# A change to a kernel

A Trainium2 kernel in Tile. Each change is traced through the code before it is run; then its result is given, and at the end why.

## The inputs

From the reference program:

~~~python
kernel_name = 'mk_gnn_resnorm_d1_gnn_r8_608c05'
~~~

The reference program's inputs, by name, type and shape:

~~~text
x: float32 [6250, 256]
src: int32 [200000]
dst: int32 [200000]
L0_gnn_W_gc: float32 [256, 256]
L0_gnn_b_gc: float32 [256]
L0_gnn_W_res: float32 [256, 256]
L0_gnn_b_res: float32 [256]
L0_gnn_Wg: float32 [256, 64]
L0_gnn_bg: float32 [64]
L0_gnn_w1: float32 [64, 256, 512]
L0_gnn_b1: float32 [64, 512]
L0_gnn_w2: float32 [64, 512, 256]
L0_gnn_b2: float32 [64, 256]
L0_gnn_gamma: float32 [256]
L0_gnn_beta: float32 [256]
~~~

## The kernel

This version passes the check below. Parts that the changes do not touch are left out, as marked.

~~~python
from contextlib import ExitStack
import concourse.bass as bass
import concourse.tile as tile
from concourse import mybir
from concourse.bass import ds
from concourse.masks import make_identity
from concourse._compat import with_exitstack
F32 = mybir.dt.float32
F32R = mybir.dt.float32r
BF16 = mybir.dt.bfloat16
FP16 = mybir.dt.float16
I32 = mybir.dt.int32
# ... lines 13 to 16 left out
PSUM = bass.MemoryType.PSUM
# ... lines 18 to 23 left out
TP = 125
NT = N // TP
D = 256
# ... lines 27 to 32 left out
NGR = 1568
# ... lines 34 to 99 left out
GD = GATHER[0][0]
# ... lines 101 to 104 left out
LG = -(-GD // 32) * 32
# ... lines 106 to 110 left out
def gnn_moe_kernel(ctx, tc, x_in, src, dst, bases, nexts, firsts, parts, lasts, W_gc, b_gc, W_res, b_res, Wg, bg, w1, b1, w2, b2,
                   gamma, beta, out):
    nc = tc.nc
    V, S, G, T = nc.vector, nc.scalar, nc.gpsimd, nc.tensor
    def floor_div(o, v, by):
        V.tensor_scalar(o, v, 1.0 / by, 0.5 / by - 0.5, op0=ALU.mult, op1=ALU.add)
        V.tensor_scalar(o, o, MAGIC, MAGIC, op0=ALU.add, op1=ALU.subtract)
# ... lines 118 to 134 left out
    mis_dram = dram.tile([128, NGR], F32, name="mis_dram")
    y_dram = dram.tile([2 * N + 128 * COLS, D], F32, name="y_dram")
    const = ctx.enter_context(tc.tile_pool(name="const", bufs=1))
    ident = const.tile([128, 128], F32, name="ident")
    make_identity(nc, ident)
    iota_f = const.tile([128, 128], F32, name="iota_f")
    G.iota(iota_f, pattern=[[1, 128]], base=0, channel_multiplier=0,
           allow_small_or_imprecise_dtypes=True)
    iota_h = const.tile([128, 512], FP16, name="iota_h")
    for k in range(4):
        V.tensor_scalar(iota_h[:, k * 128:(k + 1) * 128], iota_f, float(k * 128), None, op0=ALU.add)
    iota_2 = const.tile([128, 128, 2], BF16, name="iota_2")
    V.tensor_copy(iota_2, iota_f[:, :, None].to_broadcast([128, 128, 2]))
    pidx = const.tile([128, 1], F32, name="pidx")
    G.iota(pidx, pattern=[[0, 1]], base=0, channel_multiplier=1,
           allow_small_or_imprecise_dtypes=True)
    upto_b = const.tile([128, 128], BF16, name="upto_b")
    V.tensor_scalar(upto_b, iota_f, pidx, -1.0, op0=ALU.is_gt, op1=ALU.add)
# ... lines 153 to 161 left out
    with tc.tile_pool(name="edges", bufs=1) as ep, ExitStack() as later:
        srcg = ep.tile([128, NGR - GD], I32, name="srcg")
        nc.scalar.dma_start(out=srcg, in_=src[:, GD:])
        key = ep.tile([128, GD], F32, name="key")
        keyg = ep.tile([128, NGR - GD], FP16, name="keyg")
        lo_b = ep.tile([128, LG], BF16, name="lo_b")
# ... lines 168 to 171 left out
        shift = ep.tile([128, NC + 1], F32, name="shift")
        okd = ep.tile([128, 1], F32, name="okd")
        s_out = ep.tile([TP, NT], F32, name="s_out")
        some = ep.tile([1, 1], I32, name="some")
        redo = ep.tile([1, 1], I32, name="redo")
        def pairs(t, c0, n, m):
            return t[:, c0:c0 + n].rearrange("p (c r) -> p c r", r=2)[:, :, None, :] \
                .to_broadcast([128, n // 2, m, 2])
        def hot_pairs(o, t, c0, n, m):
            V.tensor_tensor(o, pairs(t, c0, n, m),
                            iota_2[:, None, :m, :].to_broadcast([128, n // 2, m, 2]), ALU.is_equal)
        hrow = ep.tile([TP, NT, 2 * D + 2], F32R, name="hrow")
        manual = later.enter_context(ExitStack())
        manual.enter_context(tc.manual_schedule())
        with tc.tile_pool(name="deg", bufs=1) as dp, tc.tile_pool(name="hot", bufs=2) as hp, \
                tc.tile_pool(name="ld", bufs=2) as ld, \
                tc.tile_pool(name="ps_deg", bufs=1, space=PSUM) as ps_deg, \
                tc.tile_pool(name="ps_a", bufs=2, space=PSUM) as ps_a:
            srcf = dp.tile([128, NGR], F32, name="srcf", tag="a")
            HEAD = 128
            srci = dp.tile([128, HEAD], I32, name="srci")
            nc.sync.dma_start(out=srci, in_=src[:, :HEAD])
            G.dma_start(out=srcf[:, HEAD:], in_=src[:, HEAD:])
            first = dp.tile([128, NC], F32, name="first")
            G.dma_start(out=first, in_=firsts.to_broadcast([128, NC]))
            G.dma_start(out=key[:, :GD], in_=bases.to_broadcast([128, GD]))
            part = dp.tile([128, 2, ND], F32, name="part")
            G.dma_start(out=part, in_=parts.rearrange("p (k c) -> p k c", k=2))
            G.dma_start(out=okc, in_=lasts.to_broadcast([128, ND]))
            following = dp.tile([128, NGR], F32, name="following", tag="dst")
            G.dma_start(out=following[:, :GD], in_=nexts.to_broadcast([128, GD]))
            state = {}
            def load(t):
                if t < NT and t % 2 == 0:
                    state[t] = ld.tile([TP, 2, D], F32, name="f", bufs=3)
                    node_dma(nc.sync, True, state[t], node_rows(x_in, t, 2))
            wcat = dp.tile([128, 2, 2 * D], F32, name="wcat")
            load(0)
            for k, w in enumerate((W_gc, W_res)):
                nc.sync.dma_start(out=wcat[:, :, k * D:(k + 1) * D],
                                  in_=w.rearrange("(k p) d -> p k d", p=128))
            load(2)
            wide = dp.tile([128, GD], FP16, name="wide")
            upmost = dp.tile([128, GD], FP16, name="upmost")
            rows_w = dp.tile([128, 3, ND], F32, name="rows_w")
            a = 0
            for c, (g0, k, w, n) in enumerate(DENSE):
                if c == ND - 1 or DENSE[c + 1][2] != w:
                    G.memset(wide[:, DENSE[a][0]:g0 + k * n], float(w))
                    S.activation(rows_w[:, 0, a:c + 1], ones[:, a:c + 1], AF.Copy, scale=float(w - 1))
                    a = c + 1
            for c, (g0, k, w, n) in enumerate(DENSE):
                S.activation(rows_w[:, 2, c:c + 1], ones[:, c:c + 1], AF.Copy, scale=float(n - 1 + w))
            S.activation(rows_w[:, 1, :], rows_w[:, 0, :], AF.Copy, scale=-1.0, bias=float(WIN - 1))
            at_or_past = {}
            pos = dp.tile([128, ND], F32, name="pos")
            away = dp.tile([128, 2, ND], F32, name="away")
            bad = dp.tile([128, 1], F32, name="bad")
            pidx1 = dp.tile([128, 1], F32, name="pidx1")
            G.tensor_scalar(pidx1, pidx, 1.0, None, op0=ALU.add)
            zeros = dp.tile([128, D + 2], F32, name="zeros")
            G.memset(zeros, 0.0)
            G.memset(f32(hrow[:, :, 2 * D:2 * D + 1]), 1.0)
            G.memset(f32(hrow[:, :, 2 * D + 1:]), 0.0)
            nc.scalar.dma_start(out=bsum, in_=bcast_rows(b_gc, TP))
            bres = dp.tile([128, D], F32, name="bres", tag="some")[:TP]
            nc.scalar.dma_start(out=bres, in_=bcast_rows(b_res, TP))
            nc.scalar.dma_start(out=wgate, in_=Wg.rearrange("(k p) d -> p k d", p=128))
            nc.scalar.dma_start(out=bgate, in_=bcast_rows(bg, TP))
            G.tensor_tensor(bsum, bsum, bres, ALU.add)
            limits = dp.tile([1, 2, NC], F32, name="limits")
            for k, values in enumerate((LOW, HIGH)):
                c = 0
                while c < NC:
                    m = 1
                    while c + m < NC and values[c + m] == values[c]:
                        m += 1
                    G.memset(limits[:, k, c:c + m], float(values[c]))
                    c += m
            off_place = dp.tile([1, 1], F32, name="off_place")
# ... lines 252 to 263 stand in the diff
            neg = dp.tile([128, NC], F32, name="neg")
            def windows():
                V.tensor_scalar(first, first, float(N), None, op0=ALU.min)
                V.tensor_tensor_scan(run, ones[:, :NC], first, 0.0, op0=ALU.mult, op1=ALU.max)
                V.tensor_scalar(neg, run, -1.0, None, op0=ALU.mult)
                V.tensor_copy(base_i, run[0:1, :])
                V.tensor_tensor(limits[:, 0, :], limits[:, 0, :], run[0:1, :], ALU.is_gt)
                V.tensor_tensor(limits[:, 1, :], limits[:, 1, :], run[0:1, :], ALU.is_lt)
                V.tensor_reduce(off_place, limits.rearrange("p k c -> p (k c)"), AX.X, ALU.max)
                V.memset(shift, 0.0)
                V.tensor_sub(shift[:, 1:ND], run[:, :ND - 1], run[:, 1:ND])
                V.tensor_sub(shift[:, ND:NC], run[:, ND:NC], run[:, ND - 1:NC - 1])
                V.tensor_scalar(shift, shift, pidx, None, op0=ALU.add)
                V.tensor_add(spos, first[:, :ND], neg[:, :ND])
                V.scalar_tensor_tensor(pos, part[:, 0, :], pidx, first[:, :ND], op0=ALU.add, op1=ALU.subtract)
                V.tensor_sub(okc, okc, first[:, :ND])
                V.tensor_add(okc, okc, rows_w[:, 2, :])
                V.tensor_sub(part[:, 1, :], part[:, 1, :], part[:, 0, :])
                V.tensor_tensor(away[:, 0, :], part[:, 1, :], rows_w[:, 0, :], ALU.is_gt)
                V.tensor_scalar(away[:, 1, :], part[:, 1, :], 0.0, None, op0=ALU.is_lt)
                V.tensor_add(away[:, 0, :], away[:, 0, :], away[:, 1, :])
                V.tensor_scalar(away[:, 1, :], okc, float(WIN), None, op0=ALU.is_gt)
                V.tensor_reduce(bad, away.rearrange("p k c -> p (k c)"), AX.X, ALU.max)
                V.tensor_scalar(okc, okc, pidx, None, op0=ALU.is_gt)
            def placed():
                clip = away[:, 0, :]
                V.tensor_tensor(clip, pos, rows_w[:, 1, :], ALU.min)
                V.tensor_scalar_max(clip, clip, 0.0)
                pp = ps_a.tile([ND, 128], F32, name="pp", tag="pt")
                T.transpose(pp, clip, ident)
# ... lines 294 to 300 stand in the diff
                for k in range(2):
                    T.transpose(pt[:, k, :], state[t - t % 2][:, t % 2, k * 128:(k + 1) * 128], ident[:TP, :TP])
                load(t + 4)
                state["fT", t] = ld.tile([128, 2, TP], F32, name="fT")
                S.copy(state["fT", t], pt)
            def project(t):
                pr = ps_a.tile([TP, 2 * D], F32, name="pr")
                for k in range(2):
                    T.matmul(pr, state["fT", t][:, k, :], wcat[:, k, :], start=(k == 0), stop=(k == 1))
                if t % 2 == 0:
                    state["hx"] = ld.tile([TP, 2, 2 * D], F32, name="hx")
                hx = state["hx"]
                S.copy(hx[:, t % 2, :], pr)
                if t % 2:
                    node_dma(nc.sync, False, hx[:, :, D:], node_rows(r_dram, t - 1, 2))
                    node_dma(nc.sync, True, f32(hrow[:, t - 1:t + 1, D:2 * D]), hx[:, :, :D])
            dstf = dp.tile([128, NGR], F32, name="dstf", tag="dst")
            mis = dp.tile([128, NGR], FP16, name="mis")
            off = [(S.activation, (mis[:, g0:g0 + k], dstf[:, g0:g0 + k], AF.Identity), neg[:, c:c + 1])
                   for c, (g0, k) in enumerate([(g0, k * n) for g0, k, w, n in DENSE] + GATHER)]
            YR = 2 * N // 128
            def zero_rows(r, n):
                nc.sync.dma_start(out=y_dram[0:128 * YR, :].rearrange("(p r) d -> p r d", p=128)[:, r:r + n, :],
                                  in_=zeros[:, None, :D].to_broadcast([128, n, D]))
# ... lines 325 to 334 stand in the diff
                    V.scalar_tensor_tensor(upmost, following[:, :GD], 1.0, wide, op0=ALU.add, op1=ALU.min)
                    G.dma_start(out=dstf, in_=dst)
                    windows()
                if i >= 8:
                    c = i - 8
                    if c < ND:
                        at_or_past[c] = dp.tile([128, 128], BF16, name="ind", bufs=2)
                        G.tensor_scalar(at_or_past[c], iota_f, pos[:, c:c + 1], None, op0=ALU.is_ge)
                    if 1 <= c <= ND:
                        T.matmul(held[:, c - 1:c], at_or_past[c - 1], ones_b[:, :1], start=True, stop=True)
                    if c == ND:
                        placed()
# ... lines 347 to 354 stand in the diff
                if i == 48:
                    zero_rows(YR - 1, 1)
                    nc.sync.dma_start(out=y_dram[128 * YR:2 * N, :], in_=zeros[:2 * N - 128 * YR, :D])
                if i == 6:
                    for k in range(2):
                        nc.scalar.dma_start(out=h_dram[N:N + 1, k * D:(k + 1) * D], in_=zeros[0:1, :D])
                    nc.scalar.dma_start(out=z_dram[6272:ACW, :], in_=zeros[:ACW - 6272, :])
                if i % 6 == 0 and 6 <= i <= 42:
                    r = i // 6 * 7
                    nc.scalar.dma_start(out=z_dram[0:6272, :].rearrange("(p r) d -> p r d", p=128)[:, r - 7:r, :],
                                        in_=zeros[:, None, :].to_broadcast([128, 7, D + 2]))
                if i >= 8:
# ... lines 367 to 391 stand in the diff
            V.reciprocal(s_out, s_out)
            def halves(t0):
                for t in range(t0 + 1, t0 + 10, 2):
                    for u in (t - 1, t):
                        S.activation(hrow[:, u, :D], f32(hrow[:, u, D:2 * D]), AF.Copy, scale=s_out[:, u:u + 1])
                    for u in (t - 1, t):
                        if u % 3:
                            V.scalar_tensor_tensor(hrow[:, u, D:2 * D], f32(hrow[:, u, D:2 * D]), s_out[:, u:u + 1],
                                                   f32(hrow[:, u, :D]), op0=ALU.mult, op1=ALU.subtract)
                        else:
                            whole = ld.tile([TP, D], F32, name="whole")
                            S.activation(whole, f32(hrow[:, u, D:2 * D]), AF.Copy, scale=s_out[:, u:u + 1])
                            G.tensor_tensor(hrow[:, u, D:2 * D], whole, f32(hrow[:, u, :D]), ALU.subtract)
                    if t % 5 == 4 or t % 10 == 5:
                        n = 6 if t % 10 == 5 else 4
                        node_dma(nc.sync, False, f32(hrow[:, t + 1 - n:t + 1, :2 * D]), node_rows(h_dram, t + 1 - n, n))
            halves(0)
            fd, td, wd = fit[:, :GD], t1[:, :GD], dp.tile([128, GD], FP16, name="wd")
            V.tensor_mul(fit, fit, t1)
            V.tensor_scalar(td, kd, 0.0, None, op0=ALU.is_ge)
            V.tensor_mul(fd, fd, td)
            V.tensor_tensor(wd, kd, upmost, ALU.subtract)
            V.tensor_scalar(td, wd, 0.0, None, op0=ALU.is_lt)
            halves(10)
            V.tensor_mul(fd, fd, td)
            V.scalar_tensor_tensor(t1, dstf, float(N), fit, op0=ALU.is_lt, op1=ALU.subtract)
            mf = dp.tile([128, NGR], F32, name="mf", tag="b")
            G.tensor_scalar(mf[:, :GD], t1[:, :GD], -4.0 * FAR, 4.0 * FAR, op0=ALU.mult, op1=ALU.add)
            G.tensor_scalar(mf[:, GD:], t1[:, GD:], -FAR, FAR, op0=ALU.mult, op1=ALU.add)
            G.tensor_tensor(mf, mf, dstf, ALU.add)
            G.dma_start(out=mis_dram, in_=mf)
            nmis = dp.tile([128, 1], F32, name="nmis")
            V.tensor_reduce(nmis, t1, AX.X, ALU.max)
            V.tensor_reduce(okd, pdm, AX.X, ALU.max)
            V.tensor_scalar(okd, okd, EXACT, None, op0=ALU.is_le)
            V.tensor_scalar(okc, okc, okd, None, op0=ALU.mult)
            V.tensor_sub(nmis, nmis, okd)
            halves(20)
            V.tensor_mul(wd, wide, hi_b[:, :GD])
            V.tensor_add(kd, kd, wd)
            V.tensor_scalar(kd, kd, BIG, None, op0=ALU.add)
            halves(30)
            V.tensor_mul(kd, kd, fd)
            V.tensor_scalar(key[:, :GD], kd, BIG, None, op0=ALU.subtract)
            V.tensor_copy(keyg, mis[:, GD:])
            pn = ps_a.tile([1, 128], F32, name="pn", tag="pt")
            T.transpose(pn, nmis, ident)
            nm = dp.tile([1, 1], F32, name="nm")
            V.tensor_reduce(nm, pn, AX.X, ALU.max)
            again = dp.tile([1, 1], F32, name="again")
            V.tensor_scalar(again, nm, 1.0, off_place, op0=ALU.add, op1=ALU.max)
            V.tensor_scalar(again, again, 1.0, None, op0=ALU.min)
            V.tensor_copy(redo, again)
            V.tensor_scalar(nm, nm, 1.0, float(NGU), op0=ALU.add, op1=ALU.mult)
            V.tensor_scalar(nm, nm, float(NGU), None, op0=ALU.min)
            V.tensor_copy(some, nm)
            halves(40)
        def add_to_nodes(res, idx):
            G.indirect_dma_start(out=z_dram[:, :], out_offset=bass.IndirectOffsetOnAxis(ap=idx, axis=0),
                                 in_=res, in_offset=None, compute_op=ALU.add)
        with tc.tile_pool(name="cnt", bufs=1) as cp, tc.tile_pool(name="rows", bufs=1) as rp, \
                tc.tile_pool(name="res", bufs=1) as rsp, \
                tc.tile_pool(name="hotg", bufs=2) as hg, \
                tc.tile_pool(name="hotc", bufs=2) as hc, tc.tile_pool(name="xs", bufs=1) as xs, \
                tc.tile_pool(name="ps_c", bufs=4, space=PSUM) as ps_c, \
                tc.tile_pool(name="ps_s", bufs=1, space=PSUM) as ps_s, \
                tc.tile_pool(name="ps_g", bufs=2, space=PSUM) as ps_g:
            NR = 6
            ring = []
            for i in range(NR):
                r = rp.tile([128, 2 * D + 2], F32R, name=f"r{i}")
                G.memset(f32(r[:, 2 * D:2 * D + 1]), 1.0)
                G.memset(f32(r[:, 2 * D + 1:]), 0.0)
                ring.append(r)
            def fetch(r, idx):
                G.indirect_dma_start(out=f32(r[:, :2 * D]), out_offset=None, in_=h_dram[:, :],
                                     in_offset=bass.IndirectOffsetOnAxis(ap=idx, axis=0))
            def add_rows(pg, r, hot, first, last):
                T.matmul(pg, hot, r[:, D:], start=first, stop=False)
                T.matmul(pg[:, :D], hot, r[:, :D], start=False, stop=last)
            def rows_of(col, name):
                to = rsp.tile([WIN, WIN], F32, name=name)
                V.tensor_scalar(to, iota_f, shift[:, col:col + 1], None, op0=ALU.is_equal)
                return to
            def sums_done(pg, c):
                res = rsp.tile([WIN, D + 2], F32, name="resd" if c < ND else "resg", bufs=2)
                S.copy(res, pg)
# ... lines 479 to 484 left out
            def cleared(b, t0, n):
                S.activation(counts[b][:, t0:t0 + n, :], iota_f[:, None, :].to_broadcast([128, n, WIN]), AF.Copy,
                             scale=0.0)
# ... lines 488 to 493 left out
            def hot_of(g):
                if g >= GD:
                    return
                if g % PAIRS == 0:
                    los[g // PAIRS] = hc.tile([128, PAIRS // 2, 128, 2], BF16, name="lo")
                    hot_pairs(los[g // PAIRS], lo_b, g, PAIRS, 128)
                w = DENSE[groups[g][0]][2]
                hots[g] = hc.tile([128, NT * w], BF16, name="hotk", bufs=KB, padded_shape=[128, NT * WMAX])
                V.tensor_scalar(hots[g], iota_h[:, :NT * w], key[:, g:g + 1], None, op0=ALU.is_equal)
            def count(g):
# ... lines 504 to 509 left out
                T.matmul(pc, los[g // PAIRS][:, r // 2, :, r % 2], hots.pop(g), start=(i == 0),
                         stop=(i == k - 1))
                hot_of(g + KB)
                if i == k - 1:
# ... lines 514 to 517 left out
                    S.copy(counts[c % 2][:, :, ds(live["at"][j % 8], w)], pc.rearrange("p (t w) -> p t w", w=w))
                    if c == 0 and j % 4 == 3 and j < 20:
                        cleared(1, j // 4 * 10, 10)
            def multiply(c, t):
                sm, by = banks[c % 2][:, :D + 2], counts[c % 2][:TP, t, :]
                T.matmul(sm, by, hrow[:, t, D:], start=(t == 0), stop=False)
                T.matmul(sm[:, :D], by, hrow[:, t, :D], start=False, stop=(t == NT - 1))
                if t == 25:
                    to = rsp.tile([128, WIN], F32, name="to")
                    V.tensor_scalar(to, iota_f, spos[:, c:c + 1], okc[:, c:c + 1], op0=ALU.is_equal,
                                    op1=ALU.mult)
# ... lines 529 to 531 left out
                if t == NT - 1:
                    sums = rsp.tile([128, D + 2], F32, name="sums")
                    S.copy(sums, sm)
                    live["sums"] = sums
            def spread(c):
                pw = banks[c % 2][:, :D + 2]
                T.matmul(pw, live["to"], live["sums"], start=True, stop=(c == 0))
                if c:
                    T.matmul(pw, live["over"], ends_met["dense"], start=False, stop=(c < ND - 1))
                if c == ND - 1:
                    T.matmul(pw, rows_of(ND, "overd"), ends_met["gather"], start=False, stop=True)
# ... lines 543 to 550 left out
            def x_make(z, xr, n, rows_x):
# ... lines 552 to 554 left out
                S.activation(s_in[:, :n], s_in[:, :n], AF.Sqrt)
                V.reciprocal(s_in[:, :n], s_in[:, :n])
                for u in range(n):
                    V.scalar_tensor_tensor(xr[:, u, :], z[:, u, :D], s_in[:, u:u + 1], xr[:, u, :],
                                           op0=ALU.mult, op1=ALU.add)
                node_dma(nc.sync, False, xr[:, :n, :], rows_x)
            def x_turn(bank, xr, n):
                for u in range(n):
                    for k in range(2):
                        T.transpose(bank[:, (2 * u + k) * TP:(2 * u + k + 1) * TP], xr[:, u, k * 128:(k + 1) * 128],
                                    ident[:TP, :TP])
                xT = xs.tile([128, 4 * TP], F32, name="xT", bufs=1)
                S.copy(xT[:, :2 * n * TP], bank[:, :2 * n * TP])
                return xT
            def x_logits(bank, xT, n):
                for u in range(n):
                    for k in range(2):
                        T.matmul(bank[:TP, u * E:(u + 1) * E], xT[:, (2 * u + k) * TP:(2 * u + k + 1) * TP],
# ... lines 573 to 643 left out
            def hot_rows(n):
# ... lines 645 to 649 left out
                V.tensor_tensor(hot[:, :m, :], keyg[:, g - GD:g - GD + m, None].to_broadcast([128, m, WIN]),
                                iota_f[:, None, :].to_broadcast([128, m, WIN]), ALU.is_equal)
                for u in range(m):
                    batch[n + u] = (hot[:, u, :], n + m if u == 0 else None)
            def gather(n):
# ... lines 655 to 667 left out
                if g == g0 + k - 1:
                    if not top:
                        T.matmul(live["pg"], live["overg"], ends_met["gather"], start=False, stop=True)
# ... lines 671 to 690 left out
            n_groups = nc.values_load(some, min_val=0, max_val=NGU,
                                      skip_runtime_bounds_check_because="all groups or none")
            with tc.For_i(0, n_groups, 1) as gi:
                ends = ge.tile([128, 2], F32, name="ends")
                nc.sync.dma_start(out=ends[:, 0:1], in_=mis_dram[:, ds(gi, 1)])
                V.tensor_scalar(ends[:, 1:2], ends[:, 0:1], 4.0 * FAR, -4.0 * FAR, op0=ALU.is_ge,
                                op1=ALU.mult)
                unfit = ge.tile([128, 1], F32, name="unfit")
                V.tensor_scalar(unfit, okd, -1.0, 1.0, op0=ALU.mult, op1=ALU.add)
                V.scalar_tensor_tensor(ends[:, 0:1], ends[:, 1:2], unfit, ends[:, 0:1],
                                       op0=ALU.mult, op1=ALU.add)
# ... lines 702 to 707 left out
                for k in range(2):
                    T.transpose(pe[:, k, :], ends[:, k:k + 1].to_broadcast([128, 128]), ident)
# ... lines 710 to 722 left out
                with tc.For_i(0, n_win, 1):
                    at = ge.tile([128, 1], F32, name="at")
                    V.tensor_sub(at, ends[:, 0:1], start)
                    zi = ge.tile([128, 1], I32, name="zi")
                    V.tensor_scalar(zi, pidx, start, None, op0=ALU.add)
# ... lines 728 to 730 left out
                    V.tensor_scalar(hot, iota_f, at, None, op0=ALU.is_equal)
                    add_rows(pg, ring[0], hot, True, True)
                    res = rsp.tile([WIN, D + 2], F32, name="res_e", tag="sums")
                    S.copy(res, pg)
# ... lines 735 to 752 left out
    rpool = ctx.enter_context(tc.tile_pool(name="route", bufs=1))
# ... lines 754 to 756 left out
    c0 = rpool.tile([TP, D], F32, name="c0")
# ... lines 758 to 770 left out
    G.tensor_copy(iota_e, iota_f[:TP, :E, None].to_broadcast([TP, E, NT]))
# ... lines 772 to 774 left out
    G.tensor_copy(tile_b, iota_f[:TP, :NT])
    for j in range(2):
        G.tensor_scalar(digit[:, j:j + 1], pidx[:TP], 2.0, float(j + 1), op0=ALU.mult, op1=ALU.add)
# ... lines 778 to 782 left out
    G.tensor_copy(first_of, iota_f[:TP, :E])
    for h in HAVE:
        G.tensor_tensor(first_of[:, :h], first_of[:, :h], iota_f[:TP, :h], ALU.add)
        G.tensor_scalar(first_of[:, h:], first_of[:, h:], float(h), None, op0=ALU.add)
    lower = rt.tile([E, E], F32, name="lower")
    G.tensor_scalar(lower, iota_f[:E, :E], pidx[:E], None, op0=ALU.is_lt)
    number = rt.tile([E, 128], F32, name="number")
    G.tensor_copy(number, pidx[:E].to_broadcast([E, 128]))
# ... lines 791 to 796 left out
    with tc.tile_pool(name="xw", bufs=1) as xw, tc.tile_pool(name="xl", bufs=3) as xl, \
            tc.tile_pool(name="xt", bufs=4) as xt, \
            tc.tile_pool(name="ps_x", bufs=3, space=PSUM) as ps_x:
        b1row = xw.tile([E, H], F32, name="b1row")
        turned = {}
        def turn(t):
            pt = ps_x.tile([128, 2, TP], F32, name="ptx")
            for k in range(2):
                T.transpose(pt[:, k, :], x[:, t, k * 128:(k + 1) * 128], ident[:TP, :TP])
            turned[t] = xt.tile([128, 2, TP], F32, name="xT")
            S.copy(turned[t], pt)
        def route(t):
            pl = turned["pl"]
            for k in range(2):
                T.matmul(pl[:, t - ta, :], turned[t][:, k, :], wgate[:, k, :], start=(k == 0), stop=(k == 1))
# ... lines 812 to 815 left out
        with tc.manual_schedule():
# ... lines 817 to 824 left out
            for t0, z in sums.items():
# ... lines 826 to 830 left out
                S.activation(s_in[:, :n], s_in[:, :n], AF.Sqrt)
                V.reciprocal(s_in[:, :n], s_in[:, :n])
                for t in range(t0, t0 + n):
                    V.scalar_tensor_tensor(x[:, t, :], z[:, t - t0, :D], s_in[:, t - t0:t - t0 + 1], x[:, t, :],
                                           op0=ALU.mult, op1=ALU.add)
# ... lines 836 to 849 left out
            for t in range(ta, tb):
                T.matmul(p0, ones[:TP, :TP], x[:, t, :], start=(t == ta), stop=(t == tb - 1))
            S.activation(c0, p0, AF.Copy, scale=1.0 / ((tb - ta) * TP))
# ... lines 853 to 857 left out
        for k in range(4):
            pb = ps_x.tile([128, E], F32, name="pb", tag="pl")
            T.transpose(pb, b1row[:, k * 128:(k + 1) * 128], ident[:E, :E])
            S.copy(b1T[:, k, :], pb)
# ... lines 862 to 891 left out
    for j in range(2):
        o = rt.tile([TP, E, NT], BF16, name=f"pick{j}")
        V.tensor_tensor(o, exb[:, j, None, :].to_broadcast([TP, E, NT]), iota_e, ALU.is_equal)
        pick.append(o)
    both = rt.tile([TP, E, NT], BF16, name="both")
    V.tensor_add(both, pick[0], pick[1])
    incl = rt.tile([TP, E, NT], BF16, name="incl")
    V.tensor_tensor_scan(incl.rearrange("p e t -> p (e t)"), going.rearrange("p e t -> p (e t)"),
                         both.rearrange("p e t -> p (e t)"), 0.0, op0=ALU.mult, op1=ALU.add)
    g2 = rt.tile([TP, NT], F32, name="g2")
    V.tensor_sub(g2, top[:, :, 1], top[:, :, 0])
    S.activation(g2, g2, AF.Exp)
    g1 = rt.tile([TP, NT], F32, name="g1")
    V.tensor_scalar(g1, g2, 1.0, None, op0=ALU.add)
# ... lines 906 to 910 left out
    with tc.tile_pool(name="ps_r", bufs=1, space=PSUM) as ps_r:
        cps = ps_r.tile([128, 3, E], F32, name="cps")
        T.matmul(cps[:TP, 0, :], ones_b[:TP, :TP], incl[:, :, NT - 1], start=True, stop=True)
# ... lines 914 to 917 left out
        V.scalar_tensor_tensor(scr[:E], cnt[:E], 1.0, ident[:E, :E], op0=ALU.mult, op1=ALU.mult, accum_out=own)
        more_of = rt.tile([E, 1], F32, name="more_of")
        V.scalar_tensor_tensor(scr[:E], cnt[:E], own, ones[:E, :E], op0=ALU.is_gt, op1=ALU.mult, accum_out=more_of)
        place = rt.tile([E, 1], F32, name="place")
        V.scalar_tensor_tensor(scr[:E], cnt[:E], own, lower, op0=ALU.is_equal, op1=ALU.mult, accum_out=place)
# ... lines 923 to 926 left out
        T.transpose(cps[:, 1, :], first_b.to_broadcast([E, 128]), ident[:E, :E])
        at_place = rt.tile([E, E], F32, name="at_place")
        V.tensor_scalar(at_place, iota_f[:E, :E], place, None, op0=ALU.is_equal)
        T.matmul(cps[:, 2, :], number, at_place, start=True, stop=True)
# ... lines 931 to 934 left out
        for e0 in range(0, E, EC):
            n = min(EC, E - e0)
            rk = ps_r.tile([TP, EC, NT], F32, name="rk", bufs=7)
            T.matmul(rk[:, :n, :], upto_b[:TP, :TP], both[:, e0:e0 + n, :], start=True, stop=False)
            T.matmul(rk[:, :n, :], ones_b[:TP, :TP], incl[:, e0:e0 + n, :], start=False, stop=False)
            T.matmul(rk[:, :n, :], step_b, place_b[:, e0:e0 + n, None].to_broadcast([1, n, NT]),
                     start=False, stop=True)
            for j in range(2):
                V.tensor_tensor(tmp[j][:, e0:e0 + n, :], rk[:, :n, :], pick[j][:, e0:e0 + n, :], ALU.mult)
# ... lines 944 to 946 left out
        V.scalar_tensor_tensor(scr[:E, :len(SIZES)], falls[:, 0, :], place, falls[:, 1, :], op0=ALU.is_gt,
                               op1=ALU.mult, accum_out=slots_of)
# ... lines 949 to 959 left out
    V.scalar_tensor_tensor(rank, past, -float(STEP), both_r, op0=ALU.mult, op1=ALU.add)
    floor_div(blk, rank, 128)
    V.scalar_tensor_tensor(inb, blk, -128.0, rank, op0=ALU.mult, op1=ALU.add)
    lack = rt.tile([TP, 2, NT], F32, name="lack")
    for k, c in enumerate(ENDS):
        V.scalar_tensor_tensor(lack, past, float(c), lack if k else blk, op0=ALU.is_ge, op1=ALU.add)
    col = rt.tile([TP, 2, NT], F32, name="col")
    V.scalar_tensor_tensor(col, past, 1.0, blk, op0=ALU.add, op1=ALU.add)
    V.scalar_tensor_tensor(col, lack, float(MOST), col, op0=ALU.is_lt, op1=ALU.mult)
    blk_b = rt.tile([TP, 2, NT], BF16, name="blk_b")
    V.tensor_scalar(blk_b, col, -1.0, None, op0=ALU.add)
    V.tensor_scalar(valid, rank, float(CAP), None, op0=ALU.is_lt)
    TB = 10
    def table(pool, id_t, id_p, blk_b, n):
        for t0 in range(0, NT, TB):
            for j in range(2):
                shape = [TP, TB // 2, 128, 2]
                q = pool.tile(shape, BF16, name="q")
                V.tensor_tensor(q, inb[:, j, t0:t0 + TB].rearrange("p (c r) -> p c r", r=2)[:, :, None, :]
                                .to_broadcast(shape), iota_2[:TP, None, :, :].to_broadcast(shape), ALU.is_equal)
                q_p = pool.tile(shape, BF16, name="q_p")
                S.activation(q_p, q, AF.Copy, scale=digit[:, j:j + 1])
                q_t = pool.tile(shape, BF16, name="q_t")
                V.tensor_tensor(q_t, q, tile_b[:, t0:t0 + TB].rearrange("p (c r) -> p c r", r=2)[:, :, None, :]
                                .to_broadcast(shape), ALU.mult)
                shape = [TP, TB // 2, n, 2]
                cols = pool.tile(shape, BF16, name="cols")
                V.tensor_tensor(cols, blk_b[:, j, t0:t0 + TB].rearrange("p (c r) -> p c r", r=2)[:, :, None, :]
                                .to_broadcast(shape), iota_2[:TP, None, :n, :].to_broadcast(shape), ALU.is_equal)
                for i in range(TB):
                    t = t0 + i
                    edge = dict(start=(t == 0 and j == 0), stop=(t == NT - 1 and j == 1))
                    T.matmul(id_t, q_t[:, i // 2, :, i % 2], cols[:, i // 2, :, i % 2], **edge)
                    T.matmul(id_p, q_p[:, i // 2, :, i % 2], cols[:, i // 2, :, i % 2], **edge)
    def tokens(pool, id_t, id_p, dump, n, ids, dest):
        idp = pool.tile([128, n], F32, name="idp")
        S.copy(idp, id_p)
        idf = pool.tile([128, n], F32, name="idf")
        V.scalar_tensor_tensor(idf, id_t, float(2 * TP), idp, op0=ALU.mult, op1=ALU.add)
# ... lines 999 to 1001 left out
        V.scalar_tensor_tensor(idp, idf, 0.0, dump, op0=ALU.is_equal, op1=ALU.mult)
        V.scalar_tensor_tensor(dest, idf, -1.0, idp, op0=ALU.add, op1=ALU.add)
    with tc.tile_pool(name="rt2", bufs=2) as rt2, \
            tc.tile_pool(name="ps_id", bufs=1, space=PSUM) as ps_id, \
            tc.tile_pool(name="ps_l", bufs=1, space=PSUM) as ps_l:
# ... lines 1007 to 1012 left out
        T.matmul(pn, ones[:E], over, start=True, stop=True)
# ... lines 1014 to 1021 left out
    with tc.tile_pool(name="ex", bufs=2) as xp, \
            tc.tile_pool(name="ps_t", bufs=1, space=PSUM) as ps_t, \
            tc.tile_pool(name="ps_h", bufs=4, space=PSUM) as ps_h, \
            tc.tile_pool(name="ps_y", bufs=2, space=PSUM) as ps_y:
# ... lines 1026 to 1051 left out
        def turned_in(xgs, m):
            pt = ps_t.tile([128, 2, 512], F32, name="pte")
            for k, xg in enumerate(xgs):
                n = min(128, m - k * 128)
                for kk in range(2):
                    T.transpose(pt[:, kk, k * 128:k * 128 + n], xg[:n, kk * 128:(kk + 1) * 128], ident[:n, :n])
            xgT = xp.tile([128, 2, FIRST], F32, name="xgT")
            V.tensor_copy(xgT[:, :, :m], pt[:, :, :m])
            return xgT
        def first_layer(w1s, b1_e, xgT, m):
            hT = xp.tile([128, 4, FIRST], F32, name="hT")
            def piece(c):
                ph = ps_h.tile([128, FIRST], F32, name="ph")
                for kk in range(2):
                    T.matmul(ph[:, :m], w1s[:, kk, c * 128:(c + 1) * 128], xgT[:, kk, :m], start=(kk == 0),
                             stop=(kk == 1))
                S.activation(hT[:, c, :m], ph[:, :m], AF.Gelu, bias=b1_e[:, c:c + 1])
            return hT, [lambda c=c: piece(c) for c in range(4)]
        def second_layer(w2s, b2s, hT, to, m, static):
            def block(k):
                n = min(128, m - k * 128)
                py = ps_y.tile([128, D], F32, name="py")
                for c in range(4):
                    T.matmul(py[:n], hT[:, c, k * 128:k * 128 + n], w2s[:, c, :], start=(c == 0),
# ... lines 1076 to 1094 left out
        def slotted():
# ... lines 1096 to 1098 left out
            for e in range(-1, E):
# ... lines 1100 to 1113 left out
                if e % 4 == 0 and e < NT:
                    xs = x[:, e:min(e + 4, NT), :]
                    V.tensor_tensor(xs, xs, c0[:, None, :].to_broadcast([TP, min(4, NT - e), D]), ALU.subtract)
# ... lines 1117 to 1141 left out
        with tc.For_i(0, n_left, 1), tc.tile_pool(name="all", bufs=1) as ap:
            with tc.For_i(0, E, 1) as r:
                mine = ap.tile([TP, 2, NT], F32, name="mine")
                V.tensor_scalar(mine, past, first_of[:, ds(r, 1)], None, op0=ALU.is_equal)
                V.tensor_mul(mine, mine, valid)
                V.scalar_tensor_tensor(mine, blk, 1.0, mine, op0=ALU.add, op1=ALU.mult)
# ... lines 1148 to 1162 left out
    with tc.tile_pool(name="fin", bufs=1) as fp, tc.tile_pool(name="gat", bufs=8) as gp, \
            tc.tile_pool(name="fl", bufs=2) as fl, \
            tc.tile_pool(name="ps_m", bufs=1, space=PSUM) as ps_m, tc.manual_schedule():
        eps = fp.tile([TP, 2], F32, name="eps")
        V.memset(eps, LN_EPS)
        S.activation(eps[:, 1:2], eps[:, 0:1], AF.Sqrt)
        pm = ps_m.tile([TP, D], F32, name="pm")
        pv = ps_m.tile([TP, D], F32, name="pv")
        for t0 in range(0, NT, 2):
            yr = gp.tile([TP, 2, 2, D], F32, name="yr")
            node_dma(nc.sync, True, yr.rearrange("p t j d -> p t (j d)"), node_rows(y_rows, t0, 2))
            for t in range(t0, t0 + 2):
                for j in range(2):
                    V.scalar_tensor_tensor(x[:, t, :], yr[:, t - t0, j, :], gates[:, j, t:t + 1], x[:, t, :],
                                           op0=ALU.mult, op1=ALU.add)
            sq = fl.tile([TP, 2, D], F32, name="sq", bufs=4)
            S.activation(sq, x[:, t0:t0 + 2, :], AF.Square)
            for t in range(t0, t0 + 2):
                T.matmul(pm, ones[:TP, :TP], x[:, t, :], start=(t == 0), stop=(t == NT - 1))
            for t in range(t0, t0 + 2):
                T.matmul(pv, ones[:TP, :TP], sq[:, t - t0, :], start=(t == 0), stop=(t == NT - 1))
        mean = fp.tile([TP, D], F32, name="mean")
        V.tensor_scalar(mean, pm, 1.0 / N, None, op0=ALU.mult)
        msq = fp.tile([TP, D], F32, name="msq")
        V.tensor_mul(msq, mean, mean)
        scale = fp.tile([TP, D], F32, name="scale")
        V.scalar_tensor_tensor(scale, pv, 1.0 / N, msq, op0=ALU.mult, op1=ALU.subtract)
        V.tensor_scalar(scale, scale, 0.0, BN_EPS, op0=ALU.max, op1=ALU.add)
        S.activation(scale, scale, AF.Sqrt)
        V.reciprocal(scale, scale)
        V.tensor_mul(scale, scale, gam)
        less = fp.tile([TP, D], F32, name="less")
        V.tensor_mul(less, mean, scale)
# ... lines 1196 to 1201 left out
        def scaled(t0, n):
            xs, fs = x[:, t0:t0 + n, :], fb[:, t0:t0 + n, :]
            V.tensor_tensor(xs, xs, scale[:, None, :].to_broadcast([TP, n, D]), ALU.mult)
            V.tensor_tensor(fs, fs, less[:, None, :].to_broadcast([TP, n, D]), ALU.subtract)
        def sums(t0, n):
            lm = fl.tile([TP, 5], F32, name="lm", bufs=3)
            for t in range(n):
                V.scalar_tensor_tensor(x[:, t0 + t, :], x[:, t0 + t, :], 1.0, fb[:, t0 + t, :], op0=ALU.mult,
                                       op1=ALU.add, accum_out=lm[:, t:t + 1])
            V.tensor_scalar(lm[:, :n], lm[:, :n], -1.0 / D, None, op0=ALU.mult)
            part[t0] = lm
        def squares(t0, n):
            ssq = fl.tile([TP, 5], F32, name="ssq", bufs=3)
            for t in range(n):
                sq = fl.tile([TP, D], F32, name="sq2")
                S.activation(sq, x[:, t0 + t, :], AF.Square, bias=part[t0][:, t:t + 1],
                             accum_out=ssq[:, t:t + 1])
            S.activation(ssq[:, :n], ssq[:, :n], AF.Sqrt, scale=1.0 / D, bias=eps[:, 0:1])
            part["ssq", t0] = ssq
        def rows_out(t0, n):
# ... lines 1222 to 1225 left out
            for t in range(n):
                S.activation(o[:, t, :], x[:, t0 + t, :], AF.Identity, scale=rs[:, t:t + 1], bias=lm[:, t:t + 1])
# ... lines 1228 to 1237 left out
def kernel(**inputs):
# ... lines 1239 to 1248 left out
    for name in _INS:
        a = _np.ascontiguousarray(inputs[name])
        if name in ("src", "dst"):
            p = _np.full((NGR * 128,), N if name == "src" else PAD, a.dtype)
            p[:NE] = a
            a = _np.ascontiguousarray(p.reshape(NGR, 128).T)
# ... lines 1255 to 1278 left out
~~~

## The check

Each version is built for the chip and then run in the instruction-level simulator with its race detector on. The run must end, and the outputs must be finite and agree with the reference within bounds. A version can fail by a data race, a semaphore race, a deadlock, NaN or inf, wrong values, a read of memory that it has not written, or a refusal by the build. The simulator fills memory that was never written with NaN and refuses most reads of bytes that still belong to an earlier tile. Tile gives a tile its slot at its first write; tiles of one tag take their slots in the order in which the code first writes them, while other ready work may be reordered; a deadlock over slots is found when the kernel is built.

## Change 1, to the kernel above

~~~diff
--- before.py
+++ after.py
@@ -252,12 +252,26 @@
             hi = dp.tile([128, NGR], F32, name="hi", tag="b")
             hi_b = dp.tile([128, NGR], BF16, name="hi_b")
             lo_t = dp.tile([128, NGR - LG], BF16, name="lo_t")
+            row_b = dp.tile([128, NGR], BF16, name="row_b")
+            col_b = dp.tile([128, NGR], BF16, name="col_b")
             def split(a, b):
                 floor_div(hi[:, a:b], srcf[:, a:b], TP)
                 for o, c, d in ((lo_b[:, a:min(b, LG)], a, min(b, LG)), (lo_t[:, :max(b - LG, 0)], LG, b)):
                     if c < d:
                         V.scalar_tensor_tensor(o, hi[:, c:d], -float(TP), srcf[:, c:d], op0=ALU.mult, op1=ALU.add)
                 V.tensor_copy(hi_b[:, a:b], hi[:, a:b])
+                parts_of = [(lo_b[:, c:d] if c < LG else lo_t[:, c - LG:d - LG], c, d)
+                            for c, d in ((a, min(b, LG)), (max(a, LG), b)) if c < d]
+                for lo, c, d in parts_of:
+                    V.tensor_scalar(row_b[:, c:d], lo, 64.0, -64.0, op0=ALU.is_ge, op1=ALU.mult)
+                if b - a > HEAD:
+                    S.activation(col_b[:, a:b], row_b[:, a:b], AF.Copy, scale=-NT / 64.0)
+                    V.tensor_tensor(col_b[:, a:b], col_b[:, a:b], hi_b[:, a:b], ALU.add)
+                else:
+                    V.scalar_tensor_tensor(col_b[:, a:b], row_b[:, a:b], -NT / 64.0, hi_b[:, a:b], op0=ALU.mult,
+                                           op1=ALU.add)
+                for lo, c, d in parts_of:
+                    V.tensor_tensor(row_b[:, c:d], row_b[:, c:d], lo, ALU.add)
             V.tensor_copy(srcf[:, :HEAD], srci)
             split(0, HEAD)
             run = dp.tile([128, NC], F32, name="run")
@@ -294,7 +308,7 @@
                 V.tensor_copy(places, pp[:, :NPM])
                 V.scalar_tensor_tensor(spos, spos, pidx1, held, op0=ALU.add, op1=ALU.subtract)
             CG = 32
-            degp = ps_deg.tile([128, 128], F32, name="degp")
+            degp = ps_deg.tile([128, 2 * NT], F32, name="degp")
             held = ps_deg.tile([128, ND], F32, name="held")
             def turned(t):
                 pt = ps_a.tile([128, 2, TP], F32, name="pt")
@@ -325,10 +339,10 @@
             turned(0)
             for i in range(NGR // CG):
                 c0 = i * CG
-                hot_hi = hp.tile([128, CG // 2, NT, 2], BF16, name="hot_hi")
-                hot_pairs(hot_hi, hi_b, c0, CG, NT)
-                hot_lo = hp.tile([128, CG // 2, 128, 2], BF16, name="hot_lo")
-                hot_pairs(hot_lo, *((lo_b, c0) if c0 < LG else (lo_t, c0 - LG)), CG, 128)
+                hot_row = hp.tile([128, CG // 2, 64, 2], BF16, name="hot_row")
+                hot_pairs(hot_row, row_b, c0, CG, 64)
+                hot_col = hp.tile([128, CG // 2, 2 * NT, 2], BF16, name="hot_col")
+                hot_pairs(hot_col, col_b, c0, CG, 2 * NT)
                 if i == 2:
                     split(HEAD, NGR)
                     G.tensor_tensor(following[:, :GD], following[:, :GD], key[:, :GD], ALU.subtract)
@@ -347,8 +361,8 @@
                 turned(i + 1)
                 for c in range(CG):
                     r = c % 2
-                    T.matmul(degp[64 * r:64 * r + NT, :], hot_hi[:, c // 2, :, r],
-                             hot_lo[:, c // 2, :, r], start=(c0 + c < 2), stop=(c0 + c >= NGR - 2))
+                    T.matmul(degp[64 * r:64 * r + 64, :], hot_row[:, c // 2, :, r],
+                             hot_col[:, c // 2, :, r], start=(c0 + c < 2), stop=(c0 + c >= NGR - 2))
                 project(i)
                 if i < YR // 2:
                     zero_rows(2 * i, 2)
@@ -367,25 +381,24 @@
                     for f, a, bias in off[2 * (i - 8):2 * (i - 8) + 2]:
                         f(*a, bias=bias)
             S.activation(mis[:, NGU:], dstf[:, NGU:], AF.Copy)
-            dsb = dp.tile([128, D], F32, name="dsb", tag="some")[:, :128]
-            V.memset(dsb, 0.0)
-            V.tensor_copy(dsb[:NT, :], degp[:NT, :])
-            V.tensor_copy(dsb[64:64 + NT, :], degp[64:64 + NT, :])
-            pd = ps_a.tile([TP, 128], F32, name="pd", tag="pt")
-            T.transpose(pd, dsb[:, :TP], ident)
+            dsb = dp.tile([128, D], F32, name="dsb", tag="some")[:, :2 * NT]
+            V.tensor_copy(dsb, degp)
+            pd = ps_a.tile([TP, NT], F32, name="pd", tag="pt")
+            for a, b in ((0, 64), (64, TP)):
+                for k in (0, 64):
+                    T.matmul(pd[a:b, :], ident[k:k + b - a, k:k + b - a], dsb[k:k + b - a, a // 64 * NT:a // 64 * NT + NT],
+                             start=(k == 0), stop=(k == 64))
             project(NT - 1)
-            fit = dp.tile([128, NGR], FP16, name="fit")
-            t1 = dp.tile([128, NGR], FP16, name="t1")
+            flags = dp.tile([128, 2, NGR], FP16, name="flags", tag="a")
+            fit, t1 = flags[:, 0, :], flags[:, 1, :]
             kd = dp.tile([128, GD], FP16, name="kd")
             V.tensor_tensor(kd, dstf[:, :GD], key[:, :GD], ALU.subtract)
-            V.tensor_copy(s_out, pd[:, :NT])
-            V.tensor_add(s_out, s_out, pd[:, 64:64 + NT])
+            V.tensor_scalar_max(s_out, pd, 1.0)
             dmax = dp.tile([TP, 1], F32, name="dmax")
             V.tensor_reduce(dmax, s_out, AX.X, ALU.max)
             V.scalar_tensor_tensor(dmax, bad[:TP], 2.0 * EXACT, dmax, op0=ALU.mult, op1=ALU.max)
             pdm = ps_a.tile([128, TP], F32, name="pdm", tag="pt")
             T.transpose(pdm, dmax.to_broadcast([TP, 128]), ident[:TP, :TP])
-            V.tensor_scalar_max(s_out, s_out, 1.0)
             S.activation(s_out, s_out, AF.Sqrt)
             V.tensor_scalar(fit, mis, 0.0, None, op0=ALU.is_ge)
             V.tensor_scalar(t1, mis, float(WIN), None, op0=ALU.is_lt)
~~~

### Trace

1. The diff, in order.
 - Hunk 1 adds `row_b`, `col_b` [128, NGR] BF16 in `dp` and fills them in `split`, on V and S.
 - Hunk 2 makes `degp` [128, 2*NT] instead of [128, 128].
 - Hunk 3 replaces `hot_hi`/`hot_lo` (NT and 128 wide) in `hp` with `hot_row` (64) and `hot_col` (2*NT).
 - Hunk 4 makes the degree matmul write `degp[64*r:64*r+64, :]`.
 - Hunk 5 drops the memset and partial copies of `dsb` and replaces the transpose into `pd` by four identity matmuls. It moves `fit` and `t1` into one `flags` tile with tag "a", and takes `s_out` as `max(pd, 1)`.

2. Constants. `NGR // CG` = 1568/32 = 49. `project(i)` runs for 0..48 and then `project(NT - 1)`, and `halves(0)` to `halves(40)` cover 50 tiles, so NT = 50 and N = 50*125 = 6250. YR = 12500//128 = 97, which agrees with `zero_rows(2 * i, 2)` for i < 48 plus `zero_rows(YR - 1, 1)`.

3. Space. `row_b` and `col_b` add 2*3136 = 6272 bytes; `fit` and `t1` leave, the same 6272. `flags` is 2*1568*2 = 6272 bytes, equal to `srcf` at 1568*4. Per buffer `hot_row` is 4096 and `hot_col` 6400 bytes, against 3200 and 8192 before. SBUF does not grow. `degp` at 400 bytes still takes one bank, and `pd` one bank of tag "pt". This closes.

4. Does slot "a" still hold `srcf` when `flags` is first written? The last printed reads of `srcf` are in `split(HEAD, NGR)` at i == 2. The first write to `flags` is `V.tensor_scalar(fit, mis, ...)` after the loop. Tile orders the release, and no printed wait runs backwards. Closed.

5. Writers in `split(0, HEAD)`: a=0, b=128, LG a multiple of 32. If LG >= 128 the list is one part (0, 128), the second being empty. In `split(HEAD, NGR)` the parts are (128, LG) from `lo_b` and (LG, 1568) from `lo_t[:, 0:1568-LG]`, matching the earlier writes. `b - a` = 1440 > HEAD takes the S branch; 128 takes the V branch. All columns of `row_b` and `col_b` are written. Chunks i = 0, 1, 2 and 3 read columns 0..127, already split; i = 4 starts at 128, after the split at i == 2. Closed.

6. Arithmetic for a real source. For lo = 100, hi = 7: `row_b` is first -64, `col_b` = (-64)(-50/64)+7 = 57, then `row_b` = 36. For lo = 10, hi = 7: row 10, col 7. Values stay below 128, exact in BF16. Rows run 0..63 and columns 0..99, so real nodes map one to one: columns 0..49 mean lo < 64, columns 50..99 mean lo >= 64.

7. Does every entry of `src` name a real node? The host pads: `p = _np.full((NGR * 128,), N if name == "src" else PAD, a.dtype)`, then `p[:NE] = a`. The NE line is left out, but `S.activation(mis[:, NGU:], dstf[:, NGU:], AF.Copy)` treats columns from NGU on separately from those that `off` biases, which points to whole columns of padding at the end. A pad has src = 6250.

8. Pad by hand. `floor_div`: 6250/125 + 0.004 - 0.5 = 49.504, rounded to 50 by the MAGIC add. hi = 50, lo = 6250 - 50*125 = 0. In the old code `hot_pairs(hot_hi, hi_b, c0, CG, NT)` compared 50 with 0..49, found no match, and the pad counted nowhere.

9. The same pad in the new code: `is_ge` 64 on lo = 0 gives 0, `row_b` = 0, `col_b` = 0 + 50 = 50. `hot_pairs(hot_row, row_b, c0, CG, 64)` matches row 0, and `hot_pairs(hot_col, col_b, c0, CG, 2 * NT)` compares with 0..99 and matches column 50. The matmul adds one to `degp[64*r + 0, 50]` for every pad. No printed line masks it.

10. Where column 50, row 0 goes. For (a, b) = (64, 125) the matmuls take `dsb[k:k+61, 50:100]` for k = 0 and 64 and add them into `pd[64:125, :]`. Row 0, column 50 lands in `pd[64, 0]`, the degree of node 0*125 + 64 = 64. That node gets its own degree plus all pads: 128 for each full pad column.

11. Consequence. `s_out[64, 0]` = 1/sqrt(degree + pads), too small. `halves(0)` scales `hrow[64, 0, :]` by it, and that row feeds the sums and `h_dram`. All messages of node 64 shrink, by more than half if its degree is a few tens. `dmax` also rises; if it passes EXACT then `okd` is 0 and the redo path is chosen, but that path gathers the same scaled `h_dram` rows and cannot restore them. Everything stays finite.

12. The matmul shapes in hunk 5. k = 0 uses partitions 0:64 or 0:61, k = 64 uses 64:128 or 64:125; the stationary is a diagonal block of `ident`, so an identity. Outputs start at 0 and 64, matching column tiles. `start=(k == 0)` clears quadrants 0-1 for a = 0 and 2-3 for a = 64, so neither group clears the other's bits.

13. Is there a row-tile conflict? k = 0 and k = 64 sit in different row groups and write the same bank and quadrants. The Trainium skill's PSUM page warns that two TensorE writes from different row tiles into one bank and quadrant can collide, with software responsible. Queue order alone is not said to be enough there. This stays open as a possible fault; whether the detector models it is not shown.

14. Is all of `degp` written before `V.tensor_copy(dsb, degp)`? c = 0 starts rows 0..63 and c = 1 starts rows 64..127, each over all 100 columns, in different quadrants. Full 128 partitions are written, so dropping the memset is sound. `V.tensor_scalar_max(s_out, pd, 1.0)` reads PSUM with one tensor input, which is legal; `dmax` from the clamped values changes only degrees of 0. Closed.

15. Weighing. The row-tile conflict in step 13 is possible. The pad alias in steps 8 to 11 holds on every schedule: src = N used to fall outside the one-hot and now falls on column 50. The forecast is finite but wrong values, from node 64's inflated degree and the rows and routes that depend on it. The remaining doubts are how many pads there are and how tight the bounds are.

Verdict before the run: it gives wrong values (chance of passing: 12 in 100).

### Result

The version failed with a data race.

~~~text
PsumBankConflict: PSUM bank conflict (core 0): PE WRITE(pd_2956) and the earlier PE WRITE(pd_2956) both use PSUM bank 3, partitions 0-31, and nothing orders them: the earlier instruction is PE instruction #3398 and engine PE is only synchronized with PE instructions through #3395. PSUM collision: two Tensor Engine matmuls from different row tiles (stationary operands at SBUF partitions 0 and 64, tiling mode 64x64) write the same PSUM bank quadrant (partitions 0-63 and 0-63) without ordering. The PE array runs different row tiles of one tiling mode concurrently; on trn2 this is NRT error 1004 (PSUM_COLLISION) at 4 or more fp32 columns per matmul and silently wrong sums at 1-2 columns.
Prior Instruction I-2957 :  PE Matmult wait:S[DVE_49]>=152 out=[dt.float32@pd_2956_set:[[50, 64], [1, 50]]] in=[dt.float32@dsb_2954_set:[[256, 64], [1, 50]], dt.float32@ident_66_set:[[128, 64], [1, 64]]] start_tensor_calc=True stop_tensor_calc=False tile_size=(64, 64) tile_position=(0, 0) 
Current Instruction I-2958 :  PE Matmult out=[dt.float32@pd_2956_set:[[50, 64], [1, 50]]] in=[dt.float32@dsb_2954_set+16384:[[256, 64], [1, 50]], dt.float32@ident_66_set+8256:[[128, 64], [1, 64]]] start_tensor_calc=False stop_tensor_calc=True tile_size=(64, 64) tile_position=(64, 0) 
~~~

## Trying a fix

Step 13 found it: I-2957 and I-2958 are the k = 0 and k = 64 matmuls into pd[0:64], whose operands start at partitions 0 and 64. Both must contract all 128 partitions. The pad alias of steps 8 to 10 likely remains behind it; swapping the column halves removes it.

~~~diff
--- before.py
+++ after.py
@@ -266,9 +266,8 @@
                     V.tensor_scalar(row_b[:, c:d], lo, 64.0, -64.0, op0=ALU.is_ge, op1=ALU.mult)
                 if b - a > HEAD:
-                    S.activation(col_b[:, a:b], row_b[:, a:b], AF.Copy, scale=-NT / 64.0)
-                    V.tensor_tensor(col_b[:, a:b], col_b[:, a:b], hi_b[:, a:b], ALU.add)
+                    S.activation(col_b[:, a:b], row_b[:, a:b], AF.Copy, scale=NT / 64.0, bias=float(NT))
                 else:
-                    V.scalar_tensor_tensor(col_b[:, a:b], row_b[:, a:b], -NT / 64.0, hi_b[:, a:b], op0=ALU.mult,
-                                           op1=ALU.add)
+                    V.tensor_scalar(col_b[:, a:b], row_b[:, a:b], NT / 64.0, float(NT), op0=ALU.mult, op1=ALU.add)
+                V.tensor_tensor(col_b[:, a:b], col_b[:, a:b], hi_b[:, a:b], ALU.add)
                 for lo, c, d in parts_of:
                     V.tensor_tensor(row_b[:, c:d], row_b[:, c:d], lo, ALU.add)
@@ -387,5 +386,5 @@
             for a, b in ((0, 64), (64, TP)):
                 for k in (0, 64):
-                    T.matmul(pd[a:b, :], ident[k:k + b - a, k:k + b - a], dsb[k:k + b - a, a // 64 * NT:a // 64 * NT + NT],
+                    T.matmul(pd[a:b, :], ident[:, k:k + b - a], dsb[:, NT - a // 64 * NT:2 * NT - a // 64 * NT],
                              start=(k == 0), stop=(k == 64))
             project(NT - 1)
~~~

Each `ident[:, k:k + b - a]` selects rows k onward of `dsb` with all row groups in use, so the two writes share one row tile and queue order suffices. Lower halves now use columns 50..99 and upper halves 0..49; a pad gets 50 + 50 = 100 and matches nothing. No tile grows, and all values stay exact in BF16. The remaining risk is a later fault that the race hid, such as the reuse of slot "a". Chance of passing: 88 in 100.

The patched version passed the check.

The run confirms that the bank conflict is gone; nothing was run on a chip. The full contraction cures it and keeps the split columns. "Both must contract all 128 partitions" is too strong: separate `pd` tiles, added after evacuation, would also serve. The swap of column halves guesses that the left-out `NE` leaves pads, and no run tested it alone.

## Why change 1 failed

The deciding rule is on the Trainium skill's PSUM page: different row tiles may not write one bank and quadrant at once, and software must order them. Queue order does not do so. That page measured error 1004 at four or more fp32 columns per matmul, and each of these writes 50, so a chip would be expected to report it. Before the change, one `T.transpose(pd, dsb[:, :TP], ident)` over 128 partitions wrote `pd`.

The trace in hindsight. Step 13 met the cause and left it as "a possible fault; whether the detector models it is not shown". The row starts 0 and 64, the shared output rows and the absence of any other instruction between the two matmuls were all printed, and the skill's rule with its measurement decides the case. It should have been closed as a failure.

Step 15 then ranked "The pad alias in steps 8 to 11" first. The column-50 arithmetic recounts correctly, but step 11 did not count the pads or show that they move the outputs beyond the bounds. The patched version removes the alias together with the conflict. Even if the alias alone would fail the check, it would surface only in the results, after the bank conflict.

To carry over. When matmuls from different row tiles of one tiling mode (operands that start at SBUF partitions such as 0 and 64) write one PSUM bank and quadrant, whether they accumulate or not, check for an ordering stronger than queue order between them.
